# A change to a kernel

A Trainium2 kernel in Tile for eight cores. Each change is traced through the code before it is run; then its result is given, and at the end why.

## The inputs

From the reference program:

~~~python
kernel_name = 'mk_flamingo_gated_d1_seqx_r8_376c1c'
~~~

The reference program's inputs, by name, type and shape, before any split over the cores:

~~~text
x: bfloat16 [4, 256, 256]
ctx_512: bfloat16 [4, 256, 64]
g_xattn: bfloat16 [1]
g_ffn: bfloat16 [1]
L0_xattn_Wq: bfloat16 [2048, 256]
L0_xattn_w_kc_q: bfloat16 [16, 128, 192]
L0_xattn_w_kc_kv: bfloat16 [16, 128, 64]
L0_xattn_W_qr: bfloat16 [16, 192, 64]
L0_xattn_W_kr: bfloat16 [16, 64, 64]
L0_xattn_Wo: bfloat16 [256, 2048]
L0_ffn_in_gamma: bfloat16 [256]
L0_ffn_in_beta: bfloat16 [256]
L0_ffn_agg_w: bfloat16 [256, 256]
L0_ffn_agg_b: bfloat16 [256]
L0_ffn_pn_gamma: bfloat16 [256]
L0_ffn_pn_beta: bfloat16 [256]
L0_ffn_d1_w: bfloat16 [256, 1024]
L0_ffn_d1_b: bfloat16 [1024]
L0_ffn_d2_w: bfloat16 [1024, 256]
L0_ffn_d2_b: bfloat16 [256]
L0_ffn_bc_w: bfloat16 [256, 256]
L0_ffn_bc_b: bfloat16 [256]
L0_ffn_gate_w: bfloat16 [256, 256]
L0_ffn_gate_b: bfloat16 [256]
L0_ffn_out_gamma: bfloat16 [256]
L0_ffn_out_beta: bfloat16 [256]
~~~

## The kernel

This version passes the check below.

~~~python
import numpy as np
import ml_dtypes
from concourse import mybir
import concourse.bass as bass
BF = mybir.dt.bfloat16
F32 = mybir.dt.float32
AF = mybir.ActivationFunctionType
AX = mybir.AxisListType
ALU = mybir.AluOpType
GRP = [list(range(8))]
def input_shard_spec():
    c8 = ("core_a", "core_b", "hbm")
    return {
        "x": (("core_a", "core_b"), "hbm", None),
        "L0_xattn_Wq": (c8, None),
        "L0_xattn_w_kc_q": (c8, None, None),
        "L0_xattn_w_kc_kv": (c8, None, None),
        "L0_xattn_W_qr": (c8, None, None),
        "L0_xattn_W_kr": (c8, None, None),
        "L0_xattn_Wo": (None, c8),
    }
def _consts():
    inv = 1.0 / 10000.0 ** (np.arange(0, 64, 2, dtype=np.float32) / np.float32(64))
    fr = np.arange(256, dtype=np.float32)[:, None] * inv[None, :].astype(np.float32)
    sin = np.repeat(np.sin(fr), 2, axis=-1)
    cos = np.repeat(np.cos(fr), 2, axis=-1)
    sin[:, :32] *= -1.0
    big = np.concatenate([cos.reshape(128, 128), sin.reshape(128, 128)], axis=1)
    return np.ascontiguousarray(big.astype(ml_dtypes.bfloat16))
def kernel(tc, ins, outs):
    nc = tc.nc
    V, S, P, T, Y = nc.vector, nc.scalar, nc.gpsimd, nc.tensor, nc.sync
    out = outs[0]
    ctab = nc.inline_tensor(_consts(), name="ctab")
    def nosync(later, earlier):
        tc.add_manual_dep(later.ins, earlier.ins.name,
                          mybir.DependencyInfo(mybir.DependencyClass.NoSync, mybir.DependencyReason.DATA),
                          reason="order")
    with tc.sbuf_pool(name="sb", bufs=1) as sb, tc.psum_pool(name="pw", bufs=3) as pw, \
            tc.psum_pool(name="pe", bufs=3) as pe, tc.psum_pool(name="px", bufs=2) as px:
        def t_(shape, dt, name):
            return sb.tile(shape, dt, name=name)
        xo = t_([128, 256], BF, "xo")
        cst = t_([128, 256], BF, "cst")
        idt = t_([128, 128], BF, "idt")
        wq = t_([128, 2, 256], BF, "wq")
        kcq = t_([128, 2, 192], BF, "kcq")
        wqr = t_([96, 2, 2, 64], BF, "wqr")
        wkr = t_([64, 2, 64], BF, "wkr")
        kv = t_([128, 8, 64], BF, "kv")
        wo = t_([128, 2, 256], BF, "wo")
        kckv = t_([128, 2, 64], BF, "kckv")
        vecs = t_([128, 256], BF, "vecs")
        gb = t_([128, 2], BF, "gb")
        aggw = t_([128, 2, 256], BF, "aggw")
        gatew = t_([128, 2, 256], BF, "gatew")
        bcw = t_([128, 2, 256], BF, "bcw")
        d1 = t_([128, 2, 1024], BF, "d1")
        d2 = t_([128, 8, 256], BF, "d2")
        w2 = lambda n: ins["L0_ffn_" + n].rearrange("(c p) f -> p c f", p=128)
        ident = idt[:]
        cos = cst[:, 0:128].rearrange("p (c d) -> p c d", c=2)
        sin = cst[:, 128:256].rearrange("p (c d) -> p c d", c=2)
        mhalf = t_([128, 2], F32, "mhalf")
        eps0 = t_([128, 1], F32, "eps0")
        id8 = t_([128, 128], BF, "id8")
        onesb = t_([128, 128], BF, "onesb")
        kTd = t_([128, 1024], BF, "kTd")
        kvd = t_([128, 8, 66], BF, "kvd")
        wqrT = t_([128, 2, 96], BF, "wqrT")
        wkrT = t_([128, 2, 64], BF, "wkrT")
        qlz = t_([128, 4, 32], BF, "qlz")
        tt = t_([128, 2, 3], BF, "tt")
        er = t_([128, 3, 3], BF, "er")
        k3 = t_([128, 3], BF, "k3")
        sg3 = t_([128, 2, 3], F32, "sg3")
        tg = t_([128, 2], F32, "tg")
        warm = t_([128, 4], F32, "warm")
        xlg = t_([128, 2], BF, "xlg")
        xag = t_([128, 256], BF, "xag")
        xlall = t_([128, 8, 2], BF, "xlall")
        xall = t_([128, 8, 256], BF, "xall")
        vall = t_([128, 8, 256], BF, "vall")
        plall = t_([128, 8, 2], F32, "plall")
        cxall = t_([128, 8, 128], BF, "cxall")
        fall = t_([128, 8, 256], BF, "fall")
        def rstd_of(var_ap, eps, name):
            if eps:
                ve = t_([128, 1], F32, name + "_ve")
                V.tensor_scalar_add(ve[:], var_ap, eps)
                var_ap = ve[:]
            r = t_([128, 1], F32, name + "_r")
            P.tensor_tensor(r[:], var_ap, mhalf[:, 0:1], op=ALU.pow)
            return r
        ET = mybir.EngineType
        with tc.collective(replica_groups=GRP, sems=9,
                           shared_outs=[xlall[:], xall[:], vall[:], plall[:], cxall[:], fall[:]]) as cc:
          with tc.manual_schedule(engines={ET.PE, ET.Activation, ET.DVE, ET.Pool, ET.SP}):
            s_l, s_x, s_p, s_v, s_c, *s_f = cc.sems
            row = lambda n, a=1: ins[n].rearrange("(a b) -> a b", a=a)
            Y.dma_start(out=xo[:], in_=ins["x"][0])
            S.dma_start(out=wq[:], in_=ins["L0_xattn_Wq"].rearrange("(h k) d -> k h d", k=128))
            Y.dma_start(out=wqr[:].rearrange("p h c r -> p h (c r)"),
                        in_=ins["L0_xattn_W_qr"].rearrange("h (p c) r -> p h (c r)", c=2))
            S.dma_start(out=kcq[:], in_=ins["L0_xattn_w_kc_q"].rearrange("h k q -> k h q"))
            Y.dma_start(out=wkr[:], in_=ins["L0_xattn_W_kr"].rearrange("h d r -> d h r"))
            Y.dma_start(out=cst[:], in_=ctab[:, :])
            Y.dma_start(out=wo[:], in_=ins["L0_xattn_Wo"].rearrange("(c p) k -> p c k", p=128))
            Y.dma_start(out=kckv[:], in_=ins["L0_xattn_w_kc_kv"].rearrange("h k d -> k h d"))
            Y.dma_start(out=gb[:, 0:1], in_=row("g_xattn").to_broadcast([128, 1]))
            Y.dma_start(out=gb[:, 1:2], in_=row("g_ffn").to_broadcast([128, 1]))
            V.memset(warm[:], 0.5)
            V.memset(eps0[:], 1e-5)
            V.memset(onesb[:], 1.0)
            P.memset(ident, 0.0)
            P.affine_select(out=ident, in_=ident, compare_op=ALU.not_equal, fill=1.0, base=0,
                            pattern=[[-1, 128]], channel_multiplier=1)
            P.dma_start(out=kv[:].rearrange("p (b c) d -> p b c d", c=2),
                        in_=ins["ctx_512"].rearrange("b (p c) d -> p b c d", c=2))
            V.memset(vecs[:], 0.0)
            V.memset(mhalf[:], -0.5)
            V.memset(kvd[:, :, 64:66], 1.0)
            V.memset(wkrT[:], 0.0)
            V.memset(qlz[:], 0.0)
            V.memset(tt[:], 1.0 / 256.0)
            V.memset(tt[:, :, 2:3], -1.0)
            V.memset(er[:], 0.0)
            P.memset(k3[:], 1.0 / 256.0)
            P.memset(k3[:, 2:3], -1.0 / 256.0)
            P.memset(sg3[:], 1.0 / 512.0)
            P.memset(sg3[:, :, 0:1], 1.0 / 256.0)
            P.memset(sg3[:, :, 2:3], -1.0 / 512.0)
            for i, e in enumerate((256e-11 / (1.0 + 1e-6), 256e-6, 1e-6)):
                hi = float(np.float32(e).astype(ml_dtypes.bfloat16))
                V.memset(er[0:1, i, 0:1], hi)
                V.memset(er[32:33, i, 0:1], e - hi)
            def busy(n, pool=pw, tag="w", cols=512):
                pd = pool.tile([128, cols], F32, name="pd", tag=tag)
                for _ in range(n):
                    T.matmul(pd[:], onesb[:], onesb[:].unsqueeze(1).to_broadcast([128, cols // 128, 128]), start=True, stop=True)
            vec_names = ["in_gamma", "in_beta", "agg_b", "pn_gamma", "pn_beta", "d2_b", "bc_b", "gate_b", "out_gamma", "out_beta"]
            def load_vec(eng, i):
                eng.dma_start(out=vecs[i:i + 1, :], in_=row("L0_ffn_" + vec_names[i]))
            for i in (0, 1, 2, 3, 4, 5):
                load_vec(Y, i)
            Y.dma_start(out=vecs[10:14, :], in_=row("L0_ffn_d1_b", 4))
            for i in (6, 7, 8, 9):
                load_vec(Y, i)
            Y.dma_start(out=gatew[:], in_=w2("gate_w"))
            Y.dma_start(out=bcw[:], in_=w2("bc_w"))
            busy(7)
            st = t_([128, 6], F32, "st")
            V.bn_stats(st[:], xo[:])
            mv = t_([128, 2], F32, "mv")
            V.bn_aggr(mv[:], st[:])
            sd0 = t_([128, 1], F32, "sd0")
            S.activation(sd0[:], mv[:, 1:2], AF.Sqrt, bias=eps0[:, 0:1])
            r0 = t_([128, 1], F32, "r0")
            V.reciprocal(r0[:], sd0[:])
            S.activation(warm[:, 0:1], warm[:, 3:4], AF.Tanh)
            pxl = pw.tile([128, 2], F32, name="pxl", tag="w")
            for c in range(2):
                T.matmul(pxl[:, c:c + 1], xo[:, c * 128:(c + 1) * 128], ident[:, 127:128], start=True, stop=True)
            pwr = px.tile([128, 2, 128], BF, name="pwr", tag="x")
            for c in range(2):
                for h in range(2):
                    T.transpose(pwr[h * 64:(h + 1) * 64, c, 0:96], wqr[:, h, c, :], ident[0:96, 0:96])
            x0 = t_([128, 256], BF, "x0")
            V.tensor_scalar(x0[:], xo[:], mv[:, 0:1], r0[:, 0:1], op0=ALU.subtract, op1=ALU.mult)
            pxt = px.tile([128, 2, 128], BF, name="pxt", tag="x")
            for c in range(2):
                T.transpose(pxt[:, c, :], x0[:, c * 128:(c + 1) * 128], ident)
            tcs = t_([128, 8, 64], BF, "tcs")
            tsn = t_([128, 8, 64], BF, "tsn")
            kv4 = kv[:].rearrange("p (b c) d -> p b c d", c=2)
            ts4 = tsn[:].rearrange("p (b c) d -> p b c d", c=2)
            bc4 = lambda a, lo, hi: a[:, :, lo:hi].unsqueeze(1).to_broadcast([128, 4, 2, hi - lo])
            V.tensor_copy(wqrT[:], pwr[:, :, 0:96])
            V.tensor_copy(xag[:], pxt[:].rearrange("p c f -> p (c f)"))
            n = cc.remote_dma_broadcast_einops(xall[:], xag[:], remote_sem=s_x, repeat="R p f -> S p R f")
            cc.wait_inc(s_x, n, acquire=[xall[:]])
            V.tensor_copy(xlg[:], pxl[:])
            n = cc.remote_dma_broadcast_einops(xlall[:], xlg[:], remote_sem=s_l, repeat="R p f -> S p R f")
            cc.wait_inc(s_l, n, acquire=[xlall[:]])
            P.tensor_scalar_mul(id8[:], ident, 0.125)
            P.dma_start(out=d1[:], in_=w2("d1_w"))
            P.dma_start(out=d2[:], in_=w2("d2_w"))
            P.dma_start(out=aggw[:], in_=w2("agg_w"))
            xv = xall[:].rearrange("p r (c f) -> p r c f", c=2)
            pa = [pw.tile([96, 2, 256], F32, name=f"pa{qc}", tag="w") for qc in range(2)]
            a1 = t_([96, 2, 2, 256], BF, "a1")
            def A1(qc):
                for h in range(2):
                    T.matmul(pa[qc][:, h, :], kcq[:, h, qc:192:2], wq[:, h, :], start=True, stop=True)
                S.copy(a1[:, qc], pa[qc][:])
            pkr = pe.tile([128, 64], BF, name="pkr", tag="e")
            T.transpose(pkr[:], wkr[:].rearrange("d h r -> d (h r)"), ident[0:64, 0:64])
            A1(0)
            A1(1)
            for h in range(2):
                V.tensor_copy(wkrT[h * 64:(h + 1) * 64, h, :], pkr[h * 64:(h + 1) * 64, :])
            V.tensor_mul(ts4[:, :, :, 0:32], kv4[:, :, :, 32:64], bc4(sin, 0, 32))
            V.tensor_mul(ts4[:, :, :, 32:64], kv4[:, :, :, 0:32], bc4(sin, 32, 64))
            pw2 = px.tile([96, 2, 128], F32, name="pw2", tag="x")
            for qc in range(2):
                T.matmul(pw2[:, qc, :], wqrT[:, qc, :], wkrT[:].rearrange("p h d -> p (h d)"), start=True, stop=True)
            V.tensor_mul(tcs[:].rearrange("p (b c) d -> p b c d", c=2), kv4, bc4(cos, 0, 64))
            w2s = t_([96, 2, 128], BF, "w2s")
            V.tensor_copy(w2s[:], pw2[:])
            for i in range(2):
                V.tensor_add(kvd[:, i * 4:(i + 1) * 4, 0:64], tcs[:, i * 4:(i + 1) * 4], tsn[:, i * 4:(i + 1) * 4])
            pwt = pe.tile([128, 2, 2, 128], BF, name="pwt", tag="e")
            for h in range(2):
                for oc in range(2):
                    T.transpose(pwt[:, h, oc, :], wo[:, oc, h * 128:(h + 1) * 128], ident)
            woT = t_([128, 2, 256], BF, "woT")
            S.copy(woT[:], pwt[:].rearrange("p h o f -> p h (o f)"))
            pq = px.tile([128, 2, 128], F32, name="pq", tag="x")
            for c in range(2):
                for h in range(2):
                    for qc in range(2):
                        T.matmul(pq[:, c, h * 64:(h + 1) * 64], a1[:, qc, h, c * 128:(c + 1) * 128],
                                 w2s[:, qc, h * 64:(h + 1) * 64], start=(qc == 0), stop=(qc == 1))
            qf = t_([128, 2, 128], BF, "qf")
            S.copy(qf[:], pq[:])
            S.activation(tg[:], gb[:], AF.Tanh)
            pkt = [pe.tile([128, 512], BF, name=f"pkt{i}", tag="e") for i in range(2)]
            pv = pe.tile([128, 256], F32, name="pv", tag="e")
            for i in range(8):
                if i == 4:
                    for h in range(2):
                        T.matmul(pv[h * 64:(h + 1) * 64, :], kckv[:, h, :], woT[:, h, :], start=True, stop=True)
                for g in range(2):
                    T.transpose(pkt[i // 4][g * 64:(g + 1) * 64, i % 4 * 128:(i % 4 + 1) * 128], kvd[:, i, 0:64], ident)
            vf = t_([128, 256], BF, "vf")
            S.activation(vf[:], pv[:], AF.Copy, scale=tg[:, 0:1])
            V.tensor_copy(kTd[:, 0:512], pkt[0][:])
            V.tensor_copy(kTd[:, 512:1024], pkt[1][:])
            qT = t_([128, 1024], BF, "qT")
            def Q(b, pool, tag, hold=False):
                pqt = pool.tile([128, 2, 128], F32, name="pqt", tag=tag)
                for c in range(2):
                    T.matmul(pqt[:], qf[:, c, :], xv[:, 2 * b:2 * b + 2, c, :], start=(c == 0), stop=(c == 1))
                evac = lambda: S.copy(qT[:, b * 256:(b + 1) * 256], pqt[:].rearrange("p a b -> p (a b)"))
                return evac if hold else evac()
            E = t_([128, 8, 2, 256], BF, "E")
            nm = t_([128, 4, 2, 2], BF, "nm")
            psc, pst = {}, {}
            def phase(ms=(), xs=()):
                for b, h in ms:
                    psc[b, h] = pw.tile([128, 2, 256], F32, name=f"psc{h}", tag="w")
                for b, h in xs:
                    pool, tag = (pw, "w") if (b, h) == (3, 1) else (pe, "e")
                    pst[b, h] = pool.tile([128, 2, 256], F32, name=f"pst{h}", tag=tag)
                for u in range(2):
                    for b, h in ms:
                        hd = slice(h * 64, (h + 1) * 64)
                        T.matmul(psc[b, h][:, u, :], qT[hd, (2 * b + u) * 128:(2 * b + u + 1) * 128],
                                 kTd[hd, b * 256:(b + 1) * 256], start=True, stop=True)
                    for b, h in xs:
                        hd = slice(h * 64, (h + 1) * 64)
                        T.matmul(pst[b, h][:, u, :], kTd[hd, b * 256 + u * 128:b * 256 + (u + 1) * 128],
                                 qT[hd, b * 256:(b + 1) * 256], start=(u == 0), stop=False)
            def Mv(b, h):
                V.tensor_reduce(nm[:, b, h, :], psc[b, h][:], axis=AX.X, op=ALU.max, negate=True)
            def Xe(b, h):
                for u in range(2):
                    T.matmul(pst[b, h][:, :, u * 128:(u + 1) * 128], nm[:, b, h, u:u + 1].to_broadcast([128, 128]),
                             ident.unsqueeze(1).to_broadcast([128, 2, 128]), start=False, stop=(u == 1))
                S.activation(E[:, 2 * b + h], pst[b, h][:], AF.Exp)
            cxn = t_([128, 8, 128], BF, "cxn")
            ctx = {}
            def N1p(b, pool=pw, tag="w"):
                pcx = pool.tile([128, 2, 2, 65], F32, name="pcx", tag=tag)
                for u in range(2):
                    for h in range(2):
                        for k in range(2):
                            T.matmul(pcx[:, u, h, :], E[:, 2 * b + h, k, u * 128:(u + 1) * 128], kvd[:, 2 * b + k, 0:65],
                                     start=(k == 0), stop=(k == 1))
                ctx[b] = pcx
            rb = [t_([128, 2, 2, 1], F32, f"rb{b}") for b in range(4)]
            def N1r(b):
                V.reciprocal(rb[b][:], ctx[b][:, :, :, 64:65])
            def N1m(b):
                cn = t_([128, 2, 2, 64], BF, f"cn{b}")
                V.tensor_mul(cn[:], ctx[b][:, :, :, 0:64], rb[b][:].to_broadcast([128, 2, 2, 64]))
                ctx[b] = cn
            def N1a(b):
                cn = t_([128, 2, 2, 64], BF, f"cn{b}")
                for u in range(2):
                    for h in range(2):
                        S.activation(cn[:, u, h, :], ctx[b][:, u, h, 0:64], AF.Copy, scale=rb[b][:, u, h, :])
                ctx[b] = cn
            def N2(b):
                pct = pe.tile([128, 2, 128], BF, name="pct", tag="e")
                for u in range(2):
                    T.transpose(pct[:, u, :], ctx[b][:, u].rearrange("p h d -> p (h d)"), ident)
                ctx[b] = pct
            def N3(b, eng=V):
                (S.copy if eng is S else V.tensor_copy)(cxn[:, 2 * b:2 * b + 2, :], ctx[b][:])
            pl_ = px.tile([128, 4], F32, name="pql", tag="x")
            for c in range(2):
                T.matmul(pl_[:], qf[:, c, :], xv[:, 1:8:2, c, 127], start=(c == 0), stop=(c == 1))
            V.tensor_copy(qlz[0:64, :, 0:1], pl_[0:64, :].unsqueeze(2))
            V.tensor_copy(qlz[64:128, :, 1:2], pl_[64:128, :].unsqueeze(2))
            Q(0, pw, "w")
            Q(1, pw, "w")
            Q2 = Q(2, px, "x", True)
            psl = px.tile([128, 256], F32, name="psl", tag="x")
            for b in range(4):
                T.matmul(psl[b * 32:(b + 1) * 32, :], qlz[:, b, :], kTd[:, b * 256:(b + 1) * 256], start=True, stop=True)
            phase(ms=((0, 0), (0, 1)))
            phase(ms=((1, 1),), xs=((0, 0),))
            phase(xs=((0, 1),))
            Q2()
            nml = t_([128, 1], F32, "nml")
            V.tensor_reduce(nml[:], psl[:], axis=AX.X, op=ALU.max, negate=True)
            el = t_([128, 256], BF, "el")
            S.activation(el[:], psl[:], AF.Exp, bias=nml[:, 0:1])
            Mv(0, 0)
            pet = px.tile([128, 2, 128], BF, name="pet", tag="x")
            for k in range(2):
                T.transpose(pet[:, k, :], el[:, k * 128:(k + 1) * 128], ident)
            elT = t_([128, 2, 2, 4], BF, "elT")
            S.copy(elT[:].rearrange("p k h b -> p k b h"),
                   pet[:].rearrange("p k (b j) -> p k b j", j=32)[:, :, :, 0:2])
            Xe(0, 0)
            Mv(0, 1)
            Mv(1, 1)
            Q3 = Q(3, px, "x", True)
            Q3()
            pcl = px.tile([128, 12], F32, name="pcl", tag="x")
            for k in range(2):
                T.matmul(pcl[:, 4:12], onesb[:], elT[:, k].rearrange("p h b -> p (h b)"), start=(k == 0), stop=(k == 1))
            for h in range(2):
                for b in range(4):
                    for k in range(2):
                        T.matmul(pcl[h * 64:(h + 1) * 64, b:b + 1], kvd[:, 2 * b + k, 0:64], elT[:, k, h, b:b + 1],
                                 start=(k == 0), stop=(k == 1))
            rl = t_([128, 4], F32, "rl")
            for h in range(2):
                V.reciprocal(rl[h * 64:(h + 1) * 64, :], pcl[h * 64:(h + 1) * 64, 4 + 4 * h:8 + 4 * h])
            cl = t_([128, 4], BF, "cl")
            V.tensor_mul(cl[:], pcl[:, 0:4], rl[:])
            phase(ms=((1, 0),), xs=((1, 1),))
            phase(ms=((2, 1),), xs=((1, 0),))
            Mv(1, 0)
            Mv(2, 1)
            ppl = px.tile([128, 2, 4], F32, name="ppl", tag="x")
            for c in range(2):
                T.matmul(ppl[:, c, :], id8[:], xlall[:, 1:8:2, c], start=True, stop=False)
                T.matmul(ppl[:, c, :], vf[:, c * 128:(c + 1) * 128], cl[:], start=False, stop=True)
            pls = t_([128, 8, 2], F32, "pls")
            S.copy(pls[:].rearrange("p (b u) c -> p b u c", u=2),
                   ppl[:].rearrange("p c b -> p b c").unsqueeze(2).to_broadcast([128, 4, 2, 2]))
            n = cc.remote_dma_broadcast_einops(plall[:], pls[:], remote_sem=s_p, rearrange="R p S f -> S p R f")
            cc.wait_inc(s_p, n, acquire=[plall[:]])
            n = cc.remote_dma_broadcast_einops(vall[:], vf[:], remote_sem=s_v, repeat="R p f -> S p R f")
            cc.wait_inc(s_v, n, acquire=[vall[:]])
            Xe(0, 1)
            Xe(1, 1)
            phase(ms=((2, 0),))
            pvc = px.tile([128, 2, 128], BF, name="pvc", tag="x")
            for c in range(2):
                T.transpose(pvc[:, c, :], vecs[:, c * 128:(c + 1) * 128], ident)
            vcb = t_([128, 2, 16], BF, "vcb")
            vcf = t_([128, 2, 16], F32, "vcf")
            vgb = t_([128, 2, 2, 2], BF, "vgb")
            S.copy(vcb[:], pvc[:, :, 0:16])
            S.copy(vcf[:], vcb[:])
            S.activation(vgb[:, :, 0, :], vcb[:, :, 0:2], AF.Copy, scale=16.0)
            S.activation(vgb[:, :, 1, :], vcb[:, :, 3:5], AF.Copy, scale=16.0)
            Mv(2, 0)
            Xe(1, 0)
            phase(ms=((3, 1),), xs=((2, 1),))
            phase(ms=((3, 0),), xs=((2, 0),))
            Xe(2, 1)
            def ln_sums(which=1):
                ps = px.tile([128, 3], F32, name="pss", tag="x")
                T.matmul(ps[:], onesb[:], er[:, which, :], start=True, stop=False)
                for c in range(2):
                    T.matmul(ps[:], tt[:, c, 0:1].to_broadcast([128, 128]), tt[:, c, :], start=False, stop=(c == 1))
                return ps
            def ln_v(ps, name):
                v = t_([128, 1], F32, name + "v")
                V.tensor_scalar(v[:], ps[:, 1:2], ps[:, 2:3], ps[:, 0:1], op0=ALU.mult, op1=ALU.add)
                return v
            def ln_rstd(ps, name):
                return rstd_of(ln_v(ps, name)[:], 0.0, name)
            th = [t_([128, 2], F32, f"th{k}") for k in range(4)]
            tcg = [t_([128, 2], BF, f"tcg{k}") for k in range(4)]
            step = {}
            def K_in(k):
                V.tensor_mul(tcg[k][:], th[k][:], vgb[:, :, 1, 0])
            def K_stats(k, ps):
                r = ln_rstd(ps, f"k{k}")
                thb = t_([128, 2], F32, f"thb{k}")
                V.tensor_add(thb[:], th[k][:], vcf[:, :, 5])
                step[k] = [r[:, 0:1], thb, ps]
            def K_up(k):
                pu = px.tile([128, 8], F32, name="pu", tag="x")
                for j in range(8):
                    for c in range(2):
                        T.matmul(pu[:, j:j + 1], d1[:, c, j * 128:(j + 1) * 128], tcg[k][:, c:c + 1], start=(c == 0), stop=(c == 1))
                step[k].append(pu)
            def K_mid(k):
                ps, pu = step[k][2:4]
                uc = t_([128, 8], F32, f"uc{k}")
                V.scalar_tensor_tensor(uc[:], ncg[:], ps[:, 1:2], pu[:], op0=ALU.mult, op1=ALU.add)
                step[k].append(uc)
            def K_act(k):
                hh = t_([128, 8], F32, f"hh{k}")
                V.scalar_tensor_tensor(hh[:], step[k][4][:], step[k][0], c0[:], op0=ALU.mult, op1=ALU.add)
                step[k].append(hh)
            def K_gelu(k):
                gg = t_([128, 8], BF, f"gg{k}")
                S.activation(gg[:], step[k][5][:], AF.Gelu)
                step[k].append(gg)
            def K_down(k, between=lambda: None):
                thb, gg = step[k][1], step[k][6]
                pdl = px.tile([128, 2], F32, name="pdl", tag="x")
                for c in range(2):
                    for j in range(8):
                        T.matmul(pdl[:, c:c + 1], d2[:, j, c * 128:(c + 1) * 128], gg[:, j:j + 1], start=(j == 0), stop=(j == 7))
                V.tensor_add(tt[:, :, 0], pdl[:], thb[:])
                if k < 3:
                    V.tensor_add(th[k + 1][:], pdl[:], thb[:])
                    between()
                    if k < 2:
                        K_in(k + 1)
            lnf = float(1.0 / np.sqrt(1.0 + 1e-6))
            yl = t_([128, 2], F32, "yl")
            with nc.allow_low_precision("matmul operand"):
                V.tensor_reduce(tt[:, :, 0], plall[:].rearrange("p r c -> p c r"), axis=AX.X, op=ALU.add)
            V.tensor_reduce(yl[:], plall[:].rearrange("p r c -> p c r"), axis=AX.X, op=ALU.add)
            Mv(3, 1)
            ps = ln_sums(0)
            sv = ln_v(ps, "s")
            yg = t_([128, 2], BF, "yg")
            V.scalar_tensor_tensor(yg[:], yl[:], lnf, vgb[:, :, 0, 0], op0=ALU.mult, op1=ALU.mult)
            Mv(3, 0)
            Xe(2, 0)
            phase(xs=((3, 1), (3, 0)))
            Xe(3, 1)
            pt = px.tile([128, 2, 3], F32, name="pt", tag="x")
            for i in range(2):
                for c in range(2):
                    T.matmul(pt[:, i, 0:2], aggw[:, c, i * 128:(i + 1) * 128], vgb[:, c, 0, :], start=(c == 0), stop=(c == 1))
                for c in range(2):
                    T.matmul(pt[:, i, 2:3], aggw[:, c, i * 128:(i + 1) * 128], yg[:, c:c + 1], start=(c == 0), stop=(c == 1))
            Xe(3, 0)
            N1p(0)
            pc0 = pe.tile([128, 8, 2], F32, name="pc0", tag="e")
            for j in range(8):
                for c in range(2):
                    T.matmul(pc0[:, j, :], d1[:, c, j * 128:(j + 1) * 128], vgb[:, c, 1, :], start=(c == 0), stop=(c == 1))
            sr = rstd_of(sv[:], 0.0, "s")
            nga = t_([128, 2], F32, "nga")
            V.tensor_scalar_mul(nga[:], pt[:, :, 0], -lnf)
            ca = t_([128, 2], F32, "ca")
            V.scalar_tensor_tensor(ca[:], pt[:, :, 1], 1.0 / 16.0, vcf[:, :, 2], op0=ALU.mult, op1=ALU.add)
            yc = t_([128, 2], F32, "yc")
            V.scalar_tensor_tensor(yc[:], nga[:], ps[:, 1:2], pt[:, :, 2], op0=ALU.mult, op1=ALU.add)
            S.activation(warm[:, 1:2], warm[:, 3:4], AF.Gelu)
            V.scalar_tensor_tensor(tt[:, :, 0], yc[:], sr[:, 0:1], ca[:], op0=ALU.mult, op1=ALU.add)
            V.scalar_tensor_tensor(th[0][:], yc[:], sr[:, 0:1], ca[:], op0=ALU.mult, op1=ALU.add)
            N1r(0)
            K_in(0)
            ps = ln_sums()
            K_stats(0, ps)
            N1p(1)
            K_up(0)
            ncg = t_([128, 8], F32, "ncg")
            V.tensor_scalar_mul(ncg[:], pc0[:, :, 0], -1.0)
            c0 = t_([128, 8], F32, "c0")
            V.scalar_tensor_tensor(c0[:].rearrange("p (q c) -> p q c", c=2), pc0[:, :, 1].rearrange("p (q c) -> p q c", c=2),
                                   1.0 / 16.0, vcf[:, :, 10:14].rearrange("p c q -> p q c"), op0=ALU.mult, op1=ALU.add)
            N1p(2)
            N1p(3, pe, "e")
            N1m(0)
            K_mid(0)
            K_act(0)
            N1r(1)
            N1r(2)
            N1r(3)
            N1m(1)
            N1m(3)
            N2(0)
            busy(1, pe, "e")
            K_gelu(0)
            N3(0, S)
            N1a(2)
            K_down(0, lambda: (N2(1), N3(1)))
            N2(3)
            ps = ln_sums()
            K_stats(1, ps)
            N2(2)
            K_up(1)
            N3(3, S)
            N3(2, S)
            n = cc.remote_dma_broadcast_einops(cxall[:], cxn[:], remote_sem=s_c, rearrange="R p S f -> S p R f")
            cc.wait_inc(s_c, n, acquire=[cxall[:]])
            K_mid(1)
            K_act(1)
            K_gelu(1)
            pog = pw.tile([128, 2, 256], F32, name="pog", tag="w")
            for i in range(2):
                T.matmul(pog[:, i, :], ident[:, 8 + i:9 + i].to_broadcast([128, 128]), vecs[:], start=True, stop=True)
            po = [pw.tile([128, 128], F32, name=f"po{c}", tag="w") for c in range(2)]
            for c in range(2):
                T.matmul(po[c][:], ident, xo[:, c * 128:(c + 1) * 128], start=True, stop=False)
            pg = pe.tile([128, 2, 128], F32, name="pg", tag="e")
            for i in range(2):
                T.matmul(pg[:, i, :], vecs[:, i * 128:(i + 1) * 128], ident[:, 7:8].to_broadcast([128, 128]), start=(i == 0), stop=False)
            busy(2, pe, "e")
            K_down(1)
            busy(1, pe, "e", 256)
            og = t_([128, 2, 256], F32, "og")
            S.activation(og[:], pog[:], AF.Copy, scale=tg[:, 1:2])
            def O(c, lo, hi):
                for r in range(lo, hi):
                    T.matmul(po[c][:], cxall[:, r, :], vall[:, r, c * 128:(c + 1) * 128], start=False, stop=(r == 7))
            O(0, 0, 2)
            ps = ln_sums()
            K_stats(2, ps)
            O(0, 2, 6)
            K_up(2)
            O(0, 6, 8)
            O(1, 0, 8)
            busy(1, pe, "e")
            K_mid(2)
            sty = t_([128, 2, 6], F32, "sty")
            K_act(2)
            V.bn_stats(sty[:, 0, :], po[0][:])
            K_gelu(2)
            V.bn_stats(sty[:, 1, :], po[1][:])
            mvy = t_([128, 2], F32, "mvy")
            V.bn_aggr(mvy[:], sty[:])
            r1 = rstd_of(mvy[:, 1:2], 1e-5, "ln1")
            K_down(2)
            K_in(3)
            xc = t_([128, 256], BF, "xc")
            for c in range(2):
                S.activation(xc[:, c * 128:(c + 1) * 128], po[c][:], AF.Identity, scale=-1.0, bias=mvy[:, 0:1])
            busy(1, pe, "e")
            busy(1, pe, "e", 256)
            ps = ln_sums()
            K_stats(3, ps)
            busy(1, pe, "e", 256)
            K_up(3)
            dr = t_([128, 128], BF, "dr")
            V.tensor_scalar(dr[:], ident, r1[:, 0:1], -1.0, op0=ALU.mult, op1=ALU.mult)
            px1 = pe.tile([128, 2, 128], F32, name="px1", tag="e")
            for c in range(2):
                T.matmul(px1[:, c, :], xc[:, c * 128:(c + 1) * 128], dr[:], start=True, stop=True)
            K_mid(3)
            x1T = t_([128, 2, 128], BF, "x1T")
            S.copy(x1T[:], px1[:])
            K_act(3)
            K_gelu(3)
            for i in range(2):
                for c in range(2):
                    T.matmul(pg[:, i, :], gatew[:, c, i * 128:(i + 1) * 128], x1T[:, c, :], start=False, stop=(i + c == 2))
            tgt = t_([128, 2, 128], BF, "tgt")
            S.activation(tgt[:], pg[:], AF.Tanh, scale=0.5)
            x1s = t_([128, 2, 128], BF, "x1s")
            V.tensor_mul(x1s[:], x1T[:], x1T[:])
            yb = t_([128, 256], F32, "yb")
            for c in range(2):
                V.tensor_add(yb[:, c * 128:(c + 1) * 128], og[:, 1, c * 128:(c + 1) * 128], po[c][:])
            K_down(3)
            gs = t_([128, 2, 128], BF, "gs")
            S.activation(gs[:], tgt[:], AF.Square, bias=1.0)
            g1 = t_([128, 2, 128], BF, "g1")
            V.tensor_scalar_add(g1[:], tgt[:], 1.0)
            gx = t_([128, 2, 128], BF, "gx")
            V.tensor_mul(gx[:], g1[:], x1T[:])
            pz = pw.tile([128, 2, 128], F32, name="pz", tag="w")
            T.matmul(pz[:].rearrange("p c f -> p (c f)"), dr[:], xc[:], start=True, stop=False)
            psz = px.tile([128, 3], F32, name="psz", tag="x")
            T.matmul(psz[:], onesb[:], er[:, 2, :], start=True, stop=False)
            for c in range(2):
                T.matmul(psz[:, 0:1], x1s[:, c, :], k3[:, 0:1], start=False, stop=False)
                T.matmul(psz[:, 1:3], x1T[:, c, :], k3[:, 1:3], start=False, stop=False)
            pb = pe.tile([128, 2], F32, name="pb", tag="e")
            pb2 = pw.tile([128, 2], F32, name="pb2", tag="w")
            for p in (pb, pb2):
                for i in range(2):
                    T.matmul(p[:, i:i + 1], vecs[:, i * 128:(i + 1) * 128], ident[:, 6:7], start=(i == 0), stop=False)
            for p in (pb, pb2):
                for i in range(2):
                    for c in range(2):
                        T.matmul(p[:, i:i + 1], bcw[:, c, i * 128:(i + 1) * 128], tt[:, c, 0:1], start=False, stop=(i + c == 2))
            b3 = t_([128, 2, 3], BF, "b3")
            V.tensor_mul(b3[:], sg3[:], pb[:].unsqueeze(2).to_broadcast([128, 2, 3]))
            bs = t_([128, 2], BF, "bs")
            S.activation(bs[:], pb2[:], AF.Square, scale=1.0 / 32.0)
            db = [t_([128, 128], BF, f"db{i}") for i in range(2)]
            for c in range(2):
                V.tensor_scalar(db[c][:], ident, pb[:, c:c + 1], 0.5, op0=ALU.mult, op1=ALU.mult)
            for c in range(2):
                T.matmul(psz[:, 1:3], g1[:, c, :], b3[:, c, 1:3], start=False, stop=False)
                T.matmul(psz[:, 0:1], gx[:, c, :], b3[:, c, 0:1], start=False, stop=False)
            for c in range(2):
                T.matmul(psz[:, 0:1], gs[:, c, :], bs[:, c:c + 1], start=False, stop=(c == 1))
            for c in range(2):
                T.matmul(pz[:, c, :], g1[:, c, :], db[c][:], start=False, stop=(c == 1))
            vz = t_([128, 1], F32, "vz")
            V.tensor_scalar(vz[:], psz[:, 1:2], psz[:, 2:3], psz[:, 0:1], op0=ALU.mult, op1=ALU.add)
            r2 = rstd_of(vz[:], 0.0, "ln2")
            pzf = pz[:].rearrange("p c f -> p (c f)")
            z = t_([128, 256], F32, "z")
            V.scalar_tensor_tensor(z[:], pzf, psz[:, 1:2], og[:, 0, :], op0=ALU.subtract, op1=ALU.mult)
            fin = t_([128, 256], BF, "fin")
            V.scalar_tensor_tensor(fin[:], z[:], r2[:, 0:1], yb[:], op0=ALU.mult, op1=ALU.add)
            cuts = (0, 32, 64, 96, 128)
            rows = [slice(a, b) for a, b in zip(cuts, cuts[1:])]
            for i in range(4):
                n = cc.remote_dma_broadcast_einops(fall[rows[i]], fin[rows[i]], remote_sem=s_f[i], repeat="R p f -> S p R f")
                cc.wait_inc(s_f[i], n, acquire=[fall[rows[i]]])
          ov = out.rearrange("b (u p) f -> p (b u) f", p=128)
          for arm in tc.SwitchCoreId([ET.SP, ET.Activation], n=128):
              if arm.logical % 8 == 0:
                  Y.dma_start(out=ov[:, 0, :], in_=fin[:])
                  for i in range(4):
                      (S, Y)[i % 2].dma_start(out=ov[rows[i], 1:8, :], in_=fall[rows[i], 1:8, :])
~~~

## The check

Each version is built for the chip and then run in the instruction-level simulator with its race detector on. The run must end, and the outputs must be finite and agree with the reference within bounds. A version can fail by a data race, a semaphore race, a deadlock, NaN or inf, wrong values, a read of memory that it has not written, or a refusal by the build. The simulator fills memory that was never written with NaN and refuses most reads of bytes that still belong to an earlier tile. Tile gives a tile its slot at its first write; tiles of one tag take their slots in the order in which the code first writes them, while other ready work may be reordered; a deadlock over slots is found when the kernel is built.

## Change 1, to the kernel above

~~~diff
--- before.py
+++ after.py
@@ -36,8 +36,19 @@
         tc.add_manual_dep(later.ins, earlier.ins.name,
                           mybir.DependencyInfo(mybir.DependencyClass.NoSync, mybir.DependencyReason.DATA),
                           reason="order")
-    with tc.sbuf_pool(name="sb", bufs=1) as sb, tc.psum_pool(name="pw", bufs=3) as pw, \
-            tc.psum_pool(name="pe", bufs=3) as pe, tc.psum_pool(name="px", bufs=2) as px:
+    class Banks:
+        def __init__(self, pool, tags):
+            self.pool, self.tags, self.i = pool, tags, 0
+        def order(self, *tags):
+            self.tags, self.i = tags, 0
+        def tile(self, shape, dt, name, tag):
+            if tag not in BANKS:
+                tag = self.tags[self.i % len(self.tags)]
+                self.i += 1
+            return self.pool.tile(shape, dt, name=name, tag=tag)
+    BANKS = ("w0", "w1", "w2", "e0", "e1", "e2", "x0", "x1")
+    with tc.sbuf_pool(name="sb", bufs=1) as sb, tc.psum_pool(name="ps", bufs=1) as psum:
+        pw, pe, px = Banks(psum, BANKS[0:3]), Banks(psum, BANKS[3:6]), Banks(psum, BANKS[6:8])
         def t_(shape, dt, name):
             return sb.tile(shape, dt, name=name)
         xo = t_([128, 256], BF, "xo")
@@ -246,12 +257,9 @@
             E = t_([128, 8, 2, 256], BF, "E")
             nm = t_([128, 4, 2, 2], BF, "nm")
             psc, pst = {}, {}
-            def phase(ms=(), xs=()):
-                for b, h in ms:
-                    psc[b, h] = pw.tile([128, 2, 256], F32, name=f"psc{h}", tag="w")
-                for b, h in xs:
-                    pool, tag = (pw, "w") if (b, h) == (3, 1) else (pe, "e")
-                    pst[b, h] = pool.tile([128, 2, 256], F32, name=f"pst{h}", tag=tag)
+            def phase(ms=(), xs=(), banks=()):
+                for i, (b, h) in enumerate(ms + xs):
+                    (psc if i < len(ms) else pst)[b, h] = pw.tile([128, 2, 256], F32, name=f"s{b}{h}", tag=banks[i])
                 for u in range(2):
                     for b, h in ms:
                         hd = slice(h * 64, (h + 1) * 64)
@@ -263,10 +271,11 @@
                                  qT[hd, b * 256:(b + 1) * 256], start=(u == 0), stop=False)
             def Mv(b, h):
                 V.tensor_reduce(nm[:, b, h, :], psc[b, h][:], axis=AX.X, op=ALU.max, negate=True)
-            def Xe(b, h):
+            def Xe(b, h, then=lambda: None):
                 for u in range(2):
                     T.matmul(pst[b, h][:, :, u * 128:(u + 1) * 128], nm[:, b, h, u:u + 1].to_broadcast([128, 128]),
                              ident.unsqueeze(1).to_broadcast([128, 2, 128]), start=False, stop=(u == 1))
+                then()
                 S.activation(E[:, 2 * b + h], pst[b, h][:], AF.Exp)
             cxn = t_([128, 8, 128], BF, "cxn")
             ctx = {}
@@ -303,33 +312,36 @@
                 T.matmul(pl_[:], qf[:, c, :], xv[:, 1:8:2, c, 127], start=(c == 0), stop=(c == 1))
             V.tensor_copy(qlz[0:64, :, 0:1], pl_[0:64, :].unsqueeze(2))
             V.tensor_copy(qlz[64:128, :, 1:2], pl_[64:128, :].unsqueeze(2))
-            Q(0, pw, "w")
-            Q(1, pw, "w")
-            Q2 = Q(2, px, "x", True)
-            psl = px.tile([128, 256], F32, name="psl", tag="x")
+            Q(0, pw, "w0")
+            Q(1, pw, "w1")
+            Q2 = Q(2, px, "x1", True)
+            psl = px.tile([128, 256], F32, name="psl", tag="x0")
             for b in range(4):
                 T.matmul(psl[b * 32:(b + 1) * 32, :], qlz[:, b, :], kTd[:, b * 256:(b + 1) * 256], start=True, stop=True)
-            phase(ms=((0, 0), (0, 1)))
-            phase(ms=((1, 1),), xs=((0, 0),))
-            phase(xs=((0, 1),))
+            phase(((0, 0), (0, 1)), (), ("w2", "w0"))
+            phase(((1, 1),), ((0, 0),), ("w1", "e0"))
             Q2()
+            Q3 = Q(3, pe, "e1", True)
+            phase(((1, 0),), ((0, 1),), ("x1", "e2"))
             nml = t_([128, 1], F32, "nml")
             V.tensor_reduce(nml[:], psl[:], axis=AX.X, op=ALU.max, negate=True)
             el = t_([128, 256], BF, "el")
             S.activation(el[:], psl[:], AF.Exp, bias=nml[:, 0:1])
+            Q3()
             Mv(0, 0)
-            pet = px.tile([128, 2, 128], BF, name="pet", tag="x")
+            Mv(0, 1)
+            Mv(1, 1)
+            Mv(1, 0)
+            pet = px.tile([128, 2, 128], BF, name="pet", tag="x0")
             for k in range(2):
                 T.transpose(pet[:, k, :], el[:, k * 128:(k + 1) * 128], ident)
             elT = t_([128, 2, 2, 4], BF, "elT")
             S.copy(elT[:].rearrange("p k h b -> p k b h"),
                    pet[:].rearrange("p k (b j) -> p k b j", j=32)[:, :, :, 0:2])
             Xe(0, 0)
-            Mv(0, 1)
-            Mv(1, 1)
-            Q3 = Q(3, px, "x", True)
-            Q3()
-            pcl = px.tile([128, 12], F32, name="pcl", tag="x")
+            phase(((2, 1),), ((1, 0),), ("w2", "e1"))
+            Xe(0, 1)
+            pcl = px.tile([128, 12], F32, name="pcl", tag="x0")
             for k in range(2):
                 T.matmul(pcl[:, 4:12], onesb[:], elT[:, k].rearrange("p h b -> p (h b)"), start=(k == 0), stop=(k == 1))
             for h in range(2):
@@ -342,14 +354,10 @@
                 V.reciprocal(rl[h * 64:(h + 1) * 64, :], pcl[h * 64:(h + 1) * 64, 4 + 4 * h:8 + 4 * h])
             cl = t_([128, 4], BF, "cl")
             V.tensor_mul(cl[:], pcl[:, 0:4], rl[:])
-            phase(ms=((1, 0),), xs=((1, 1),))
-            phase(ms=((2, 1),), xs=((1, 0),))
-            Mv(1, 0)
-            Mv(2, 1)
-            ppl = px.tile([128, 2, 4], F32, name="ppl", tag="x")
-            for c in range(2):
-                T.matmul(ppl[:, c, :], id8[:], xlall[:, 1:8:2, c], start=True, stop=False)
-                T.matmul(ppl[:, c, :], vf[:, c * 128:(c + 1) * 128], cl[:], start=False, stop=True)
+            phase(((2, 0),), ((1, 1),), ("w0", "e0"))
+            ppl = px.tile([128, 2, 4], F32, name="ppl", tag="x1")
+            Xe(1, 1, lambda: [T.matmul(ppl[:, c, :], id8[:], xlall[:, 1:8:2, c], start=(c == 0), stop=False) for c in range(2)]
+               + [T.matmul(ppl[:, c, :], vf[:, c * 128:(c + 1) * 128], cl[:], start=False, stop=(c == 1)) for c in range(2)])
             pls = t_([128, 8, 2], F32, "pls")
             S.copy(pls[:].rearrange("p (b u) c -> p b u c", u=2),
                    ppl[:].rearrange("p c b -> p b c").unsqueeze(2).to_broadcast([128, 4, 2, 2]))
@@ -357,24 +365,25 @@
             cc.wait_inc(s_p, n, acquire=[plall[:]])
             n = cc.remote_dma_broadcast_einops(vall[:], vf[:], remote_sem=s_v, repeat="R p f -> S p R f")
             cc.wait_inc(s_v, n, acquire=[vall[:]])
-            Xe(0, 1)
-            Xe(1, 1)
-            phase(ms=((2, 0),))
-            pvc = px.tile([128, 2, 128], BF, name="pvc", tag="x")
+            Mv(2, 0)
+            Xe(1, 0)
+            pvc = px.tile([128, 2, 128], BF, name="pvc", tag="x0")
             for c in range(2):
                 T.transpose(pvc[:, c, :], vecs[:, c * 128:(c + 1) * 128], ident)
             vcb = t_([128, 2, 16], BF, "vcb")
             vcf = t_([128, 2, 16], F32, "vcf")
             vgb = t_([128, 2, 2, 2], BF, "vgb")
             S.copy(vcb[:], pvc[:, :, 0:16])
-            S.copy(vcf[:], vcb[:])
-            S.activation(vgb[:, :, 0, :], vcb[:, :, 0:2], AF.Copy, scale=16.0)
-            S.activation(vgb[:, :, 1, :], vcb[:, :, 3:5], AF.Copy, scale=16.0)
-            Mv(2, 0)
-            Xe(1, 0)
-            phase(ms=((3, 1),), xs=((2, 1),))
-            phase(ms=((3, 0),), xs=((2, 0),))
+            P.tensor_scalar_mul(vgb[:, :, 0, :], vcb[:, :, 0:2], 16.0)
+            P.tensor_scalar_mul(vgb[:, :, 1, :], vcb[:, :, 3:5], 16.0)
+            P.tensor_copy(vcf[:], vcb[:])
+            phase(((3, 1),), ((2, 0),), ("w1", "e2"))
+            Mv(2, 1)
+            Xe(2, 0)
+            phase(((3, 0),), ((2, 1),), ("w0", "e0"))
+            Mv(3, 1)
             Xe(2, 1)
+            phase((), ((3, 1), (3, 0)), ("e1", "w2"))
             def ln_sums(which=1):
                 ps = px.tile([128, 3], F32, name="pss", tag="x")
                 T.matmul(ps[:], onesb[:], er[:, which, :], start=True, stop=False)
@@ -430,17 +439,15 @@
                         K_in(k + 1)
             lnf = float(1.0 / np.sqrt(1.0 + 1e-6))
             yl = t_([128, 2], F32, "yl")
+            V.tensor_reduce(yl[:], plall[:].rearrange("p r c -> p c r"), axis=AX.X, op=ALU.add)
             with nc.allow_low_precision("matmul operand"):
                 V.tensor_reduce(tt[:, :, 0], plall[:].rearrange("p r c -> p c r"), axis=AX.X, op=ALU.add)
-            V.tensor_reduce(yl[:], plall[:].rearrange("p r c -> p c r"), axis=AX.X, op=ALU.add)
-            Mv(3, 1)
-            ps = ln_sums(0)
-            sv = ln_v(ps, "s")
             yg = t_([128, 2], BF, "yg")
             V.scalar_tensor_tensor(yg[:], yl[:], lnf, vgb[:, :, 0, 0], op0=ALU.mult, op1=ALU.mult)
             Mv(3, 0)
-            Xe(2, 0)
-            phase(xs=((3, 1), (3, 0)))
+            px.order("x1", "x0")
+            ps = ln_sums(0)
+            sv = ln_v(ps, "s")
             Xe(3, 1)
             pt = px.tile([128, 2, 3], F32, name="pt", tag="x")
             for i in range(2):
@@ -449,6 +456,8 @@
                 for c in range(2):
                     T.matmul(pt[:, i, 2:3], aggw[:, c, i * 128:(i + 1) * 128], yg[:, c:c + 1], start=(c == 0), stop=(c == 1))
             Xe(3, 0)
+            pw.order("w1", "w0", "w2")
+            pe.order("e2", "e0", "e1")
             N1p(0)
             pc0 = pe.tile([128, 8, 2], F32, name="pc0", tag="e")
             for j in range(8):
~~~

### Trace

1. The diff in order.
   - Pools: three PSUM pools (3+3+2 slots) become one pool `ps` with `bufs=1`. A `Banks` wrapper names the tags w0-w2, e0-e2, x0-x1. A generic tag walks `self.tags[self.i % len(self.tags)]`; an explicit tag bypasses the counter.
   - `phase` takes bank names; `Xe` takes a `then` callback.
   - Scores: Q, psl, psc, pst, pet, pcl, ppl and pvc get explicit banks, and the Mv/Xe/phase order is new.
   - `ppl`: the matmul order and start flags change, issued inside `Xe(1, 1)`.
   - `vgb` and `vcf` move from ScalarE to GpSimd.
   - The `yl`/`tt` reductions swap, and `ln_sums(0)` moves after `Mv(3, 0)`.
   - `px.order("x1", "x0")`, `pw.order("w1", "w0", "w2")` and `pe.order("e2", "e0", "e1")` restart the counters.

2. Space: eight tags with one slot each, every tile at most 2 KiB per partition ([128, 2, 256] F32 is 2048 bytes). That makes 8 banks, which is exactly the PSUM the Trainium skill gives (8 banks of 2 KiB). It fits.

3. First trips of the rotation. pw: busy w0, pxl w1, pa0 w2, pa1 w0. pe: pkr e0, pwt e1, pkt0 e2, pkt1 e0, pv e1. px: pwr x0, pxt x1, pw2 x0, pq x1, pql x0. Each predecessor is evacuated before its successor is written: pkr by the `wkrT` copies before pkt1, pwt by `woT` before pv, pq by `qf` before Q2. Busy in w0 has no reader before pa1.

4. Does any explicit bank in the score section meet a live tile?
   - Q0 takes w0 after `S.copy(a1...)` of pa1, and Q1 takes w1 after `xlg`. psc00 takes w2 after pa0's copy; psc01 takes w0 after Q0's copy; psc11 takes w1 after Q1's copy; pst00 takes e0 after kTd's second copy.
   - Q3 takes e1 after `vf`. psc10 takes x1 after `Q2()`, which is issued before it. pst01 takes e2 after kTd's first copy.
   - psc21 takes w2 after `Mv(0, 0)`; pst10 takes e1 after `Q3()`. psc20 takes w0 after `Mv(0, 1)`; pst11 takes e0 after the Exp of `Xe(0, 0)`. ppl takes x1 after `Mv(1, 0)`.
   - psc31 takes w1 after `Mv(1, 1)`; pst20 takes e2 after the Exp of `Xe(0, 1)`. psc30 takes w0 after `Mv(2, 0)`; pst21 takes e0 after the Exp of `Xe(1, 1)`. pst31 takes e1 after the Exp of `Xe(1, 0)`; pst30 takes w2 after `Mv(2, 1)`.
   - x0 runs psl, pet, pcl, pvc, each read out before the next.

   Every release here stands earlier in program order, so this section closes.

5. Is each `nm` written before its Xe? `Mv(0, 0)`, `Mv(0, 1)`, `Mv(1, 1)` and `Mv(1, 0)` all precede `Xe(0, 0)`. `Mv(2, 0)` and `Mv(2, 1)` precede `Xe(2, 0)`, `Mv(3, 1)` precedes `Xe(2, 1)`, and `Mv(3, 0)` precedes `Xe(3, 1)`. qT for b=3 comes from `Q3()`, before phase (3,1). No stale read appears.

6. Does `start=(c == 0)` on ppl lose a partial sum? The Trainium skill's PSUM page says a first matmul clears the written bits of the whole bank in the quadrants it writes, and that a later matmul without the flag overwrites where the bit is clear. The id8 matmul for c=0 clears and writes columns 0-3. For c=1 it finds clear bits on columns 4-7 and overwrites. Both vf matmuls then add. The sums are right, and better protected than two starts would be in this interleaving.

7. GpSimd operands: `vgb`, `vcb` and `vcf` are all `t_` tiles in SBUF, so the PSUM ban is not touched. `vcb` is written by `S.copy(vcb[:], pvc...)` first, and Tile supplies the cross-engine wait. Scaling bf16 by 16 is exact. The readers `yg` and pt follow. Nothing wrong here.

8. px after the restart: pss x1 (after ppl's `pls` copy), pt x0 (after pvc), pss x1 (after `yc`), pu0 x0 (after pt's readers), pdl0 x1 (after `K_mid(0)`), pss x0, pu1 x1, pdl1 x0. Each predecessor's reads come earlier.

9. pw after the restart: pcx0 w1, pcx1 w0, pcx2 w2, pog w1, po0 w0, po1 w2, pz w1, pb2 w0. pog follows `N1m(0)`, po1 follows `N1a(2)`, pz follows `og`, and pb2 follows `yb`. All closed.

10. pe after `pe.order("e2", "e0", "e1")`, counted call by call:
    - 0 pc0 e2; 1 `N1p(3, pe, "e")` e0; 2 `N2(0)` e1; 3 `busy(1, pe, "e")` e2;
    - 4 `N2(1)`, inside `K_down(0, ...)`, e0; 5 `N2(3)` e1; 6 `N2(2)` e2;
    - 7 pg e0; 8 `busy(2, pe, "e")`, one tile, e1; 9 `busy(1, pe, "e", 256)` e2;
    - 10 `busy(1, pe, "e")` after `O(1, 0, 8)`: 10 % 3 = 1, so e0.

    Up to entry 9 each predecessor is done: pcx3 by `N1m(3)`, pct1 by `N3(1)`, pct3 and pct2 by the ScalarE `N3` calls.

11. Is pg finished when entry 10 asks for e0? pg was opened with `ident[:, 7:8]` and `stop=False`. Its later accessors are `T.matmul(pg[:, i, :], gatew[:, c, ...], x1T[:, c, :], start=False, ...)` and `S.activation(tgt[:], pg[:], AF.Tanh, scale=0.5)`. Both stand after `K_up(3)`, long after this busy. The tag e0 has one slot, so the busy matmul must wait for pg's release, which depends on those gate matmuls. They are on TensorE behind the busy matmul, and `tc.manual_schedule(engines={ET.PE, ...})` keeps the written order there.

12. Could the old code have had the same cycle? Its tag `"e"` had three interchangeable slots. With pg holding one, this busy could take a free one of the other two, since slots come from a free pool. Under fixed names e1 and e2 may be free, but the wrapper has already chosen e0. No later `order` call in the file skips e0, so the cycle stands.

13. Forecast: the score section's bank plan, the flags and the moved GpSimd work hold up. The round-robin over e2, e0, e1 hands the long-lived pg's bank to a filler matmul that precedes pg's own last writes on the same engine. This is certain on every schedule and is met at slot allocation in the build, ahead of any numeric effect. A deadlock is expected.

Verdict before the run: it deadlocks (chance of passing: 4 in 100).

### Result

The version deadlocked.

~~~text
concourse.bass_interp.DeadlockException: Deadlock detected!
Tile pd_771 (needed by I-772, InstMatmult from kernel.py::151) is waiting for a slot of tag 'e0' of pool 'ps' (bufs=1); all of that tag's slots are held by pg_698.
If the tiles on a line above must be live at the same time, raise bufs= for their tag or give some of them another tag.
Core 0, ins I-789, InstMatmult from kernel.py::433 deadlocked waiting for instruction I-772, InstMatmult from kernel.py::151 to start in instruction I-789
Core 0, ins I-790, InstMatmult from kernel.py::433 deadlocked waiting for instruction I-789, InstMatmult from kernel.py::433 to start in instruction I-790
Core 0, ins I-791, InstMatmult from kernel.py::433 deadlocked waiting for instruction I-790, InstMatmult from kernel.py::433 to start in instruction I-791
Core 0, ins I-798, InstMatmult from kernel.py::433 deadlocked waiting for instruction I-796, InstMatmult from kernels/tile_own_7
~~~

## Trying a fix

Steps 10 and 11 found it: `pd_771` (I-772) is entry 10's filler waiting for `e0`, and `pg_698` is `pg`. Entry 13, the filler before `K_up(3)`, repeats the slip. A repair must exclude `e0` after `pg` opens; one rotation restart there covers both.

~~~diff
--- before.py
+++ after.py
@@ -520,4 +520,5 @@
                 T.matmul(po[c][:], ident, xo[:, c * 128:(c + 1) * 128], start=True, stop=False)
             pg = pe.tile([128, 2, 128], F32, name="pg", tag="e")
+            pe.order("e1", "e2")
             for i in range(2):
                 T.matmul(pg[:, i, :], vecs[:, i * 128:(i + 1) * 128], ident[:, 7:8].to_broadcast([128, 128]), start=(i == 0), stop=False)
~~~

After `pg`, the six fillers alternate e1, e2; `px1` then gets e1 and `pb` e2. Pct3 and pct2 are copied out before the first two fillers, and fillers have no readers, so every wait points backwards. The count stays at eight banks. The px and pw rotations recount without a cycle. The remaining risk is a numeric or race fault in the rearranged score section that the deadlock hid; it looks small. Chance of passing: 89 in 100.

The patched version passed the check.

The run confirms that the deadlock is gone and that nothing it hid fails the check; it was not run on a chip. The patch cures the fault. "A repair must exclude `e0` after `pg` opens" is too wide: only until the Tanh, since `pb` comes later. It bars e0 from `pb` too, although `pb` gets e2 with or without the patch. By the count, placing the same `pe.order("e1", "e2")` just before the filler after `O(1, 0, 8)` would also serve; that was not run. Entry 13's hazard was not tested alone.

## Why change 1 failed

The deciding rule, from the message and the code, is that a tag's only slot must be released by accessors written before its next tile's first write, where those accessors and that write share an engine that keeps the written order. Before the change, the shared tag "e" had three slots, so a filler could take another one while one was held.

On a chip. The build stops while the instructions are being ordered, so no program exists and nothing reaches a chip.

The trace in hindsight. Steps 10 and 11 decided it, and both hold: the call-by-call count and the written order of the TensorE work are borne out by the first run.

Step 11 rested on `manual_schedule` keeping the written TensorE order; the message fits that. The clearance of the score section, the `ppl` flags and the GpSimd moves is settled only so far as the patched version still has those lines and passed in the simulator.

To carry over. When a shared pool of slots is replaced by fixed one-slot tags handed out in rotation, count every call from the last reset, fillers included, and check that a long-lived tile's tag is not dealt again before its last use on the same in-order engine.
